# A change to a kernel

A Trainium2 kernel in raw Bass. Each change is traced through the code before it is run; then its result is given, and at the end why.

## The inputs

From the reference program:

~~~python
kernel_name = 'mk_recurrent_d1_jaxref_r8_fd75f4'
~~~

The reference program's inputs, by name, type and shape:

~~~text
L0_attn_hidden: float32 [2, 1024, 128]
L0_attn_norm1_w: float32 [128]
L0_attn_norm2_w: float32 [128]
L0_attn_g_wq: float32 [128, 128]
L0_attn_g_kv_down: float32 [128, 32]
L0_attn_g_k_up: float32 [32, 32]
L0_attn_g_v_up: float32 [32, 32]
L0_attn_g_wo: float32 [128, 128]
L0_attn_l_wq: float32 [128, 128]
L0_attn_l_wk: float32 [128, 32]
L0_attn_l_wv: float32 [128, 32]
L0_attn_l_wo: float32 [128, 128]
L0_ffn_router_weight: float32 [8, 128]
L0_ffn_router_bias: float32 [8]
L0_ffn_gate_up_proj: float32 [8, 512, 128]
L0_ffn_gate_up_proj_bias: float32 [8, 512]
L0_ffn_down_proj: float32 [8, 128, 256]
L0_ffn_down_proj_bias: float32 [8, 128]
~~~

## The kernel

This version passes the check below. Parts that the changes do not touch are left out, as marked.

~~~python
import math
import concourse.bass as bass
from concourse import mybir
from contextlib import ExitStack
B, S, D = 2, 1024, 128
T = S // 128
H, KVH, HD = 16, 4, 8
J = H // KVH
WIN = 32
E, I = 8, 256
TOPK = 4
LIMIT, ALPHA = 7.0, 1.702
LN_EPS, RMS_EPS = 1e-5, 1e-6
HEADS = H + KVH
QK = HEADS * HD
PROJ = QK + KVH * HD
PARTS = 4
QKSCALE = 64.0
EXP_SCALE = 1.0 / (QKSCALE * QKSCALE * HD ** 0.5)
MAGIC = float(0x5F3759DF)
CH = 512
NCH = S // CH
IT = I // 128
WSCALE = 32.0
ACC = WSCALE * WSCALE
SILU_MAX = ALPHA * LIMIT / (1.0 + math.exp(-ALPHA * LIMIT))
HU = NCH * E * IT
FIRST_FILLS = 53
DOWN_LAG = 3
HOLD = 3
UNITS = [(b, t, kt) for b in range(B) for t in range(T) for kt in [t] + list(range(t))]
NU, NG = len(UNITS), len(UNITS) // B
ENDS = {u: UNITS[u][0] * T + UNITS[u][1] for u in range(NU) if u + 1 == NU or UNITS[u + 1][:2] != UNITS[u][:2]}
LAG = 2
TURNS = {}
for end, tile in sorted(ENDS.items()):
    TURNS[max([end + 4] + [step + 2 * LAG + 1 for step in TURNS])] = tile
STAGES = [(b, ph) for ph in ("g", "l") for b in range(B)]
BETWEEN = range(1, 6)
HT = T // 2
HH = HT * HEADS
BLK = S // WIN
QW = 2 * WIN
VW = 16
NPAIRS = B * T // 2
Q_STEPS = ("stats", "std", "norm", "xT", "project0", "project1", "logits", "swap", "squares", "newton1",
           "newton2", "newton3", "rotate", "split", "copies", "turn", "kz")
R_STEPS = ("compare", "max", "rank", "choose", "weigh", "wT0", "wT1")
NW = (4 * E + 2 * E) // 4
NGUW = E
def schedule():
    def spread(main, side):
        out, at = [], 0
        for i, m in enumerate(main):
            to = (i + 1) * len(side) // len(main)
            out += [m] + side[at:to]
            at = to
        return out
    def flat(groups):
        return [step for group in groups for step in group]
    def Q(qh, first="stats", last="kz"):
        return [("Q", qh, k) for k in Q_STEPS[Q_STEPS.index(first):Q_STEPS.index(last) + 1]]
    def R(b, first="compare", last="wT1"):
        return [("R", b, k) for k in R_STEPS[R_STEPS.index(first):R_STEPS.index(last) + 1]]
    def G(lo, hi):
        return [("G", u) for u in range(lo, hi)]
    def result(b):
        return [("O", b * NCH + c) for c in range(NCH)]
    steps = []
    weights = [("W", n) for n in range(NW + 1)]
    lows = [("V", n) for n in range(NGUW)]
    steps += Q(0, "stats", "std") + Q(0, "norm", "xT") + [("P",)] + Q(1, "stats", "stats") + Q(0, "project0", "project1")
    steps += spread(Q(0, "swap", "squares") + Q(0, "logits", "logits") + Q(0, "newton1", "rotate"), weights[:NW])
    steps += Q(0, "split", "turn") + Q(1, "std", "norm") + weights[NW:] + [("G", -1)] + Q(1, "xT", "xT")
    between = [[] for _ in range(NU + 8)]
    def place(at, groups):
        for i, group in enumerate(groups):
            between[at + i] += group
    def one_by_one(items):
        return [[item] for item in items]
    place(0, [Q(1, "project0", "project1"), Q(1, "logits", "logits") + Q(1, "swap", "squares")] + one_by_one(Q(1, "newton1", "turn")))
    for i, low in enumerate(lows):
        place(12 + 3 * i, [[low]])
    place(10, [Q(2, "stats", "stats"), Q(2, "std", "std"), Q(2, "norm", "norm")])
    at = 13
    for qh in range(2, 6):
        if qh == 4:
            place(at, one_by_one(R(0, "wT0")))
            at += 2
        groups = one_by_one(Q(qh, "xT", "project1") + (Q(qh, "logits", "logits") if qh < 4 else []) + Q(qh, "swap", "turn"))
        place(at, groups)
        if qh >= 4:
            place(at + len(groups) + 3, [Q(qh, "kz")])
        if qh < 5:
            place(at + len(groups) - 3, one_by_one(Q(qh + 1, "stats", "norm")))
        length = len(groups)
        if qh in (3, 5):
            place(at, one_by_one(R(qh // 4, "compare", "weigh")))
        at += length
    place(at, one_by_one(R(1, "wT0")))
    for u in range(NU + 2):
        steps += [("G", u)] + between[u]
    steps += sum(between[NU + 2:], [])
    fills = []
    for n in range(B * HU + DOWN_LAG):
        fills += [("F", n, 0), ("F", n, 1)]
        g, r = divmod(n - DOWN_LAG, E * IT)
        if n >= DOWN_LAG and r == E * IT - 1:
            fills += [("Y", g, 0)]
        if n > DOWN_LAG and r == 0 and g > 0:
            fills += [("Y", g - 1, 1)]
    fills += [("Y", B * NCH - 1, 1)]
    def burst(r):
        return [("burst", r)]
    def open_bursts(steps):
        out, waiting, halves, held, hold = [], None, 0, [], 0
        for step in steps:
            kind, r, *k = step
            if kind == "burst":
                assert waiting is None and not held
                waiting = r
                continue
            if kind == "L" and (held or (k == ["values"] and (waiting == r or hold))):
                held.append(step)
                continue
            out.append(step)
            if kind != "F":
                continue
            if waiting is not None and halves:
                halves -= 1
                if not halves:
                    out += [("S", 2 * waiting + 1, half) for half in range(2)]
                    waiting, hold = None, HOLD
            elif waiting is not None and k == [0]:
                out += [("S", 2 * waiting, half) for half in range(2)]
                out += [("E", 2 * waiting + i, half) for i in range(2) for half in range(2)]
                halves = 2
            elif hold:
                hold -= 1
                if not hold:
                    out += held
                    held = []
        assert waiting is None and not held
        return out
    def pair(r):
        before, now = r > 0, r < NPAIRS
        return ([burst(r)] if now else []) + ([[("L", r - 1, "turn back")]] if before else []) + ([[("L", r, "values")]] if now else []) \
            + ([[("L", r - 1, "project")]] if before else []) + ([[("L", r, "turn")]] if now else [])
    first = one_by_one(G(NU + 2, max(TURNS) + 2 * LAG + 1)) + spread(sum([pair(r) for r in range(NPAIRS // B)], []), one_by_one(Q(6) + Q(7)))
    last = sum([pair(r) for r in range(NPAIRS // B, NPAIRS + 1)], [])
    second = last[:4] + one_by_one(result(0)) + last[4:]
    at = len(fills) * FIRST_FILLS // 100
    steps += open_bursts(flat(spread(one_by_one(fills[:at]), first)) + flat(spread(one_by_one(fills[at:]), second)))
    steps += result(B - 1)
    return steps
def gated_attention_moe_kernel(nc, hidden, n1, n2, g_wq, g_kvd, g_ku, g_vu, g_wo, l_wq, l_wk, l_wv, l_wo,
                               r_w, r_b, gu_w, gu_b, dn_w, dn_b, c32, c16, out):
    fp32, fp16, i32 = mybir.dt.float32, mybir.dt.float16, mybir.dt.int32
    ALU = mybir.AluOpType
    ACT = mybir.ActivationFunctionType
    AXX = mybir.AxisListType.X
    SCHEDULE = schedule()
    ctx = ExitStack()
    with ctx:
        def sb(name, shape, dt=fp32):
            return ctx.enter_context(nc.sbuf_tensor(name, shape, dt))
        def sem(name):
            return ctx.enter_context(nc.semaphore(name))
        k32 = sb("k32", [128, c32.shape[1]])
        ident = k32[:, 0:128]
        earlier = k32[:, 128:192]
        rope = {"g": k32[:, 192:320], "l": k32[:, 320:448]}
        on = sb("on", [128, 2, 128])
        wq_in = {"g": on[:, 0, :], "l": on[:, 1, :]}
        wkv_in = sb("wkv_in", [128, 2 * KVH * HD])
        kvd = sb("kvd", [128, 32])
        kvdT = sb("kvdT", [32, 128])
        kvu = sb("kvu", [32, 2 * KVH * HD])
        norm_w = {"g": sb("n1w", [128, 1]), "l": sb("n2w", [128, 1])}
        wproj = {"g": sb("wproj_g", [128, PROJ]), "l": sb("wproj_l", [128, PROJ])}
        wo = {"g": sb("wo_g", [128, D]), "l": sb("wo_l", [128, D])}
        rw_in = sb("rw_in", [E, D])
        rwT = sb("rwT", [128, E])
        rb = sb("rb", [128, E])
        gub_in = sb("gub_in", [4 * E, 128])
        gub = sb("gub", [128, E, 2 * IT])
        guh = sb("guh", [128, 4 * E, 128], fp16)
        gul = sb("gul", [128, 4 * E, 128], fp16)
        dnT = sb("dnT", [128, 2 * E, D])
        dnb = sb("dnb", [E, D])
        xs = sb("xs", [128, B, T, D])
        x = sb("x", [128, B, T, D])
        xT = sb("xT", [128, HT * 128])
        xh = sb("xh", [128, B, S], fp16)
        xl = sb("xl", [128, B, S], fp16)
        xsq = sb("xsq", [128, HT, D])
        wide = xsq[:, 0:2, :].rearrange("p a b -> p (a b)")[:, 0:128 + WIN]
        stats = sb("stats", [128, HT, 6])
        mv = sb("mv", [128, HT, 2])
        rs = sb("rs", [128, 2, 4, HT])
        ntmp = sb("ntmp", [128, 2, HH])
        qk = sb("qk", [128, HH, HD])
        rot = sb("rot", [128, HH, HD])
        rtmp = sb("rtmp", [128, HH, HD])
        sq = sb("sq", [128, HH, HD])
        msq = sb("msq", [128, HH])
        rn = sb("rn", [128, HH])
        stk = sb("stk", [128, HH, PARTS, HD], fp16)
        qkT = sb("qkT", [128, B, J + 1, S + WIN], fp16)
        qT = qkT[:, :, 0:J, :]
        kT = qkT[:, :, J, :]
        kz = sb("kz", [128, B, BLK, KVH * WIN], fp16)
        v = sb("v", [128, B, T, KVH, 32])
        P = sb("P", [128, 4, KVH * 512])
        vb = sb("vb", [128, B, BLK, KVH * VW])
        band = sb("band", [128, QW])
        oT = sb("oT", [128, 3, 512])
        onT = sb("onT", [128, 2, 128])
        rec = sb("rec", [128, 2, H])
        lg = sb("lg", [128, B, T, E])
        pair_gt = sb("pair_gt", [128, T * E * E])
        pair_eq = sb("pair_eq", [128, T * E * E])
        rank = sb("rank", [128, T * E])
        cw = sb("cw", [128, T, E])
        mx = sb("mx", [128, 2, T])
        wT = sb("wT", [E, B, S])
        wb = sb("wb", [128, E, CH])
        act_in = P[:, 3, :].rearrange("p (a b) -> p a b", b=CH)
        up = P[:, 2, :].rearrange("p (a b) -> p a b", b=CH)
        yT = sb("yT", [128, CH])
        YS = [pair_gt[:, :], pair_eq[:, :]]
        gu_scaled = wb[:, :, :]
        staging = P[:, :, :].rearrange("p a b -> p (a b)")
        gu_in = staging[:, 0:4 * E * 128].rearrange("p (m d) -> p m d", d=128)
        dn_in = staging[:, 4 * E * 128:6 * E * 128].rearrange("p (e i) -> p e i", i=I)
        ps = ctx.enter_context(nc.psum_tensor("ps", [128, 4096], fp32))
        def bank(i, n=1):
            return ps[:, i * 512:(i + n) * 512]
        PAIR = [bank(0, 2), bank(4, 2)]
        OB = [bank(2), bank(6)]
        M = bank(3)
        SIDE = bank(7)
        LS = [bank(0), bank(1)]
        LO = bank(2)
        LOH = KVH * VW
        RING = [bank(4), bank(5), bank(6)]
        Y = bank(7)
        def local_p(lt):
            n = lt % 4
            at = (n % 2) * 4 * J * QW
            return P[:, n // 2, at:at + 4 * J * QW].rearrange("p (a j q) -> p a j q", a=4, j=J)
        def q_banks(qh):
            if qh == 0:
                return [bank(0), bank(1), bank(2), bank(3)]
            return [SIDE if qh < 6 else LO] * 4
        w_dram = nc.dram_tensor("combine_rows", [B, E, S], fp32, kind="Internal").ap()
        s_prep = sem("projection_weights_loaded")
# ... lines 258 to 324 left out
        def _(sp):
            def load_x(b, h):
                sp.dma_start(xs[:, b, h * HT:(h + 1) * HT, :],
                             hidden[b, h * HT * 128:(h + 1) * HT * 128, :].rearrange("(t p) d -> p t d", p=128)).then_inc(s_x[2 * b + h], 16)
# ... lines 329 to 346 left out
            def v_blocks(b):
                if b == 0:
                    sp.wait_ge(s_vz, 4 * B * KVH)
                sp.wait_ge(s_pev, 4 * (B + b + 1))
                for kb in range(4):
                    for c in range(KVH):
                        sp.dma_start(vb[32 * c:32 * c + 32, b, kb:BLK:4, VW * c:VW * c + HD], v[32 * kb:32 * kb + 32, b, :, c, 0:HD]).then_inc(s_vb[b], 16)
            def broadcast(g, half):
                b, c = divmod(g, NCH)
                if g > 0:
                    sp.wait_ge(s_gw_, (g - 1) * E * IT + (half + 1) * E * IT // 2)
                es = slice(half * E // 2, (half + 1) * E // 2)
                sp.dma_start(wb[:, es, :], w_dram[b, es, c * CH:(c + 1) * CH].rearrange("(o e) s -> o e s", o=1)
                             .to_broadcast([128, E // 2, CH])).then_inc(s_wb[half], 16)
            def qkv(qh, k):
                q, h = divmod(qh, 2)
                b, ph = STAGES[q]
                if k == "turn":
                    sp.wait_ge(s_stk, qh + 1)
                    if qh == 0:
                        sp.wait_ge(s_zero, 5)
                    for t in range(HT):
                        at = (h * HT + t) * 128
                        sp.dma_start(qkT[:, b, :, at:at + 128], stk[:, t * HEADS:(t + 1) * HEADS, :, :].rearrange("p a b d -> p (a b d)"),
                                     transpose=True).then_inc(s_turn[h * HT + t], 16)
                    if ph == "l" and h == 1:
                        v_blocks(b)
            def router(b, k):
                if k == "wT1":
                    sp.wait_ge(s_wts, 2 * (b + 1))
                    sp.dma_start(w_dram[b, :, :], wT[:, b, :]).then_inc(s_wst, 16)
                    if b == 0:
                        sp.wait_ge(s_wst, 16)
                        sp.wait_ge(s_tl, NGUW)
                        for half in range(2):
                            broadcast(0, half)
            def ffn(n, part):
                if part == 1 and n % (E * IT // 2) == 0 and 0 < n <= (B * NCH - 1) * E * IT:
                    m = n // (E * IT // 2) - 1
                    if m // 2 + 1 == NCH and m % 2 == 0:
                        sp.wait_ge(s_wst, 16 * B)
                    broadcast(m // 2 + 1, m % 2)
            def result(g):
                b, c = divmod(g, NCH)
                sp.wait_ge(s_out, g + 1)
                sp.dma_start(out[b, c * CH:(c + 1) * CH, :].rearrange("(t p) d -> p t d", p=128),
                             YS[c].rearrange("p (t d) -> p t d", d=D)).then_inc(s_st, 16)
            steps = {"Q": qkv, "R": router, "F": ffn, "O": result}
            for kind, *args in SCHEDULE:
                if kind in steps:
                    steps[kind](*args)
            sp.wait_ge(s_st, B * NCH * 16)
        @block.tensor
        def _(pe):
# ... lines 401 to 404 left out
            def value_bank_evacuated():
                pe.wait_ge(s_o, B * T + values_out[0])
                if tokens_out[0]:
                    pe.wait_ge(s_xts, tokens_out[0])
                if heads_out[0]:
                    pe.wait_ge(s_pev, heads_out[0])
                if results_out[0]:
                    pe.wait_ge(s_yd, results_out[0])
# ... lines 413 to 415 left out
            def first_weights():
                pe.wait_ge(s_pe_, 2)
                nc.tensor.matmul(SIDE[:, 128:192], kvdT[:, :], kvu[:, :], start=True, stop=True).then_inc(s_pw, 1)
            def weights(n):
# ... lines 420 to 425 left out
                if n >= NW:
                    return
                if n >= 3:
                    pe.wait_ge(s_te, n - 2)
                for i in range(4):
                    m = 4 * n + i
                    src = gu_in[:, m, :] if m < 4 * E else dn_in[:, (m - 4 * E) // IT, ((m - 4 * E) % IT) * 128:((m - 4 * E) % IT + 1) * 128]
                    last = nc.tensor.transpose(RING[n % 3][:, i * 128:(i + 1) * 128], src, ident)
                last.then_inc(s_tp, 1)
            def qkv(qh, k):
                q, h = divmod(qh, 2)
                b, ph = STAGES[q]
                XT, PR0, PR1, LG = q_banks(qh)
                if k == "xT":
                    if ph == "g":
                        pe.wait_ge(s_xn, qh + 1)
                    else:
                        pe.wait_ge(s_x1, b * T + (h + 1) * HT)
                    if qh > 0:
# ... lines 445 to 456 left out
                if k in ("project0", "project1"):
                    i = int(k[-1])
                    if i == 0:
# ... lines 460 to 462 left out
                        if qh == 4:
                            pe.wait_ge(s_pe_, 7)
                    elif qh > 0:
                        pe.wait_ge(s_pev, 2 * qh + 1)
                    if qh >= 6:
# ... lines 468 to 480 left out
            def router(b, k):
                if k in ("wT0", "wT1"):
                    i = int(k[-1])
                    if i == 0:
                        pe.wait_ge(s_cw, b + 1)
                        pe.wait_ge(s_pev, 8 + 4 * b)
                        pe.wait_ge(s_lgs, 2 * B)
                    else:
                        pe.wait_ge(s_wts, 2 * b + 1)
                    for j in range(HT):
                        last = nc.tensor.transpose(SIDE[0:E, j * 128:(j + 1) * 128], cw[:, i * HT + j, :], ident)
                    last.then_inc(s_wtp, 1)
# ... lines 493 to 507 left out
            def pv(u):
                b, t, kt = UNITS[u]
                p = b * T + t
                first = kt == t
                if first and p >= 2:
                    pe.wait_ge(s_o, p - 1)
                pe.wait_ge(s_ex, 2 * u + 2)
                if first:
                    pe.wait_ge(s_mk, 2 * p + 2)
                for c in range(KVH):
                    last = nc.tensor.matmul(OB[p % 2][32 * c:32 * c + 32, :], v[:, b, kt, c, :], P[:, u % 4, c * 512:(c + 1) * 512],
                                            start=first, stop=u in ENDS)
                last.then_inc(s_pv, 1)
            def o_transpose(p):
                if p > 0:
                    pe.wait_ge(s_x1, p)
                pe.wait_ge(s_o, p + 1)
                for j in range(J):
                    last = nc.tensor.transpose(M[:, j * 128:(j + 1) * 128], oT[:, p % 3, j * 128:(j + 1) * 128], ident)
                last.then_inc(s_ot, 1)
            def on_transpose(p):
                pe.wait_ge(s_on, p + 1)
                nc.tensor.transpose(M[:, 0:128], on[:, p % 2, :], ident).then_inc(s_ont, 1)
            def project_out(p):
                pe.wait_ge(s_ons, p + 1)
                nc.tensor.matmul(M[:, 128:256], onT[:, p % 2, :], wo["g"][:, :], start=True, stop=True).then_inc(s_wo, 1)
            def global_step(u):
                if u - 2 * LAG in TURNS:
                    project_out(TURNS[u - 2 * LAG])
                if u + 1 < NU:
                    scores(u + 1, 0)
                if u - LAG in TURNS:
                    on_transpose(TURNS[u - LAG])
                if 0 <= u - 2 < NU:
                    pv(u - 2)
                if u in TURNS:
                    o_transpose(TURNS[u])
                if u + 1 < NU:
                    scores(u + 1, 1)
            def local_scores(lt, half):
                b, t = divmod(lt, T)
                n = 2 * lt + half
                if n == 0:
                    pe.wait_ge(s_ex, 2 * NU)
                else:
                    pe.wait_ge(s_lex, n - 1)
                if t == 0 and half == 0:
                    pe.wait_ge(s_kz, 2 * b + 2)
                    for i in range(T):
                        pe.wait_ge(s_turn[i], 16 * (B + b + 1))
                s = LS[n % 2]
                for i in range(2):
                    at = t * 128 + (2 * half + i) * WIN
                    last = nc.tensor.matmul(s[:, i * J * QW:(i + 1) * J * QW], kz[:, b, 4 * t + 2 * half + i, :], qT[:, b, :, at:at + QW],
                                            start=True, stop=True)
                last.then_inc(s_lsc, 1)
            def local_pv(r):
                b, t0 = divmod(2 * r, T)
                value_bank_evacuated()
                values_out[0] = r + 1
# ... lines 568 to 571 left out
                for kb in range(4):
                    n = QW if kb < 3 else WIN
                    for i in range(2):
                        lt, t = 2 * r + i, t0 + i
# ... lines 576 to 583 left out
            def local_step(r, k):
                p = B * T + r
                if k == "values":
                    local_pv(r)
                if k == "turn":
                    pe.wait_ge(s_x1, p)
                    pe.wait_ge(s_o, p + 1)
                    for j in range(J):
                        last = nc.tensor.transpose(M[:, j * 128:(j + 1) * 128], oT[:, r % 3, j * 128:(j + 1) * 128], ident)
                    last.then_inc(s_ot, 1)
                if k == "turn back":
                    pe.wait_ge(s_on, p + 1)
                    for i in range(2):
                        last = nc.tensor.transpose(M[:, i * 128:(i + 1) * 128], on[:, i, :], ident)
                    last.then_inc(s_ont, 1)
                if k == "project":
                    pe.wait_ge(s_ons, p + 1)
                    for i in range(2):
                        last = nc.tensor.matmul(M[:, 256 + i * 128:256 + (i + 1) * 128], onT[:, i, :], wo["l"][:, :], start=True, stop=True)
                    last.then_inc(s_wo, 1)
            def ffn(n, part):
                g, r = divmod(n, E * IT)
                e, i = divmod(r, IT)
                b, x0 = g // NCH, (g % NCH) * CH
                def hidden(quarter, m, done):
                    if m >= 3:
                        pe.wait_ge(s_gs if (m - 3) % 2 == 0 else s_us, (m - 3) // 2 + 1)
                    for w, src in ((guh, xh), (guh, xl), (gul, xh)):
                        last = nc.tensor.matmul(RING[m % 3], w[:, 4 * e + quarter, :], src[:, b, x0:x0 + CH],
                                                start=(w, src) == (guh, xh), stop=w is gul)
                    last.then_inc(done, 1)
                if n == 0 and part == 0:
                    pe.wait_ge(s_ex, 2 * NU)
                    pe.wait_ge(s_tl, NGUW)
                if n % HU == 0 and n < B * HU and part == 0:
                    pe.wait_ge(s_xl, 2 * b + 2)
                    pe.wait_ge(s_xh, 2 * b + 2)
                if n < B * HU and part == 0:
                    if n == 1:
                        pe.wait_ge(s_o, B * T)
                    hidden(i, 2 * n, s_g)
                if n < B * HU and part == 1:
                    hidden(IT + i, 2 * n + 1, s_u)
                if n >= DOWN_LAG and part == 1:
                    m = n - DOWN_LAG
                    g, r = divmod(m, E * IT)
                    if r == 0 and g > 0:
                        pe.wait_ge(s_ys, g)
# ... lines 632 to 634 left out
                    if r == 0:
                        c = g % NCH
                        nc.tensor.matmul(Y, dnb[:, :], wT[:, g // NCH, c * CH:(c + 1) * CH], start=True, stop=False)
                    pe.wait_ge(s_a, m + 1)
                    nc.tensor.matmul(Y, dnT[:, r, :], up[:, m % 4, :], start=False, stop=r == E * IT - 1).then_inc(s_dn, 1)
            def y_back(g, k):
                if k == 1:
                    pe.wait_ge(s_ys, g + 1)
                    value_bank_evacuated()
                    results_out[0] = g + 1
                    for i in range(CH // 128):
                        last = nc.tensor.transpose(LO[:, i * 128:(i + 1) * 128], yT[:, i * 128:(i + 1) * 128], ident)
                    last.then_inc(s_yt, 1)
            steps = {"P": first_weights, "Q": qkv, "R": router, "G": global_step, "S": local_scores, "L": local_step, "F": ffn, "Y": y_back,
                     "W": weights}
            for kind, *args in SCHEDULE:
                if kind in steps:
                    steps[kind](*args)
        @block.scalar
        def _(act):
            def weights(n):
                if n >= NW:
                    return
                act.wait_ge(s_tp, n + 1)
                if n < NGUW:
                    nc.scalar.activation(gu_scaled[:, n, :], RING[n % 3], ACT.Copy, scale=WSCALE)
                    nc.scalar.activation(guh[:, 4 * n:4 * n + 4, :].rearrange("p a b -> p (a b)"), RING[n % 3], ACT.Copy,
                                         scale=WSCALE).then_inc(s_te, 1)
                else:
                    m = 4 * (n - NGUW)
                    nc.scalar.activation(dnT[:, m:m + 4, :].rearrange("p a b -> p (a b)"), RING[n % 3], ACT.Copy,
                                         scale=1.0 / (ALPHA * ACC)).then_inc(s_te, 1)
            def qkv(qh, k):
                q, h = divmod(qh, 2)
                b, ph = STAGES[q]
                banks = q_banks(qh)
                if k == "xT":
                    if qh in BETWEEN:
                        return
                    act.wait_ge(s_xtp, qh + 1)
                    if qh > 0:
# ... lines 676 to 682 left out
            def router(b, k):
                if k == "rank":
                    act.wait_ge(s_lx, b + 1)
                    if b > 0:
                        act.wait_ge(s_wts, 2 * b)
                    nc.scalar.activation(cw[:, :, :], lg[:, b, :, :], ACT.Exp).then_inc(s_le, 1)
            def global_step(u):
                if 0 <= u < NU:
                    for part in range(2):
                        act.wait_ge(s_sc, 2 * u + part + 1)
                        if part == 0 and u >= 4:
                            act.wait_ge(s_pv, u - 3)
                        nc.scalar.activation(P[:, u % 4, part * 1024:(part + 1) * 1024], PAIR[part], ACT.Exp,
                                             scale=EXP_SCALE).then_inc(s_ex, 1)
            def local_job(lt, half):
                b = lt // T
                if lt == 0 and half == 0:
                    act.wait_ge(s_pv, NU)
                if lt >= 4 and half == 0:
                    act.wait_ge(s_lpv, (lt - 3) // 2 + 1)
                n = 2 * lt + half
                act.wait_ge(s_lsc, n + 1)
                nc.scalar.activation(local_p(lt)[:, 2 * half:2 * half + 2, :, :].rearrange("p a j q -> p (a j q)"), LS[n % 2],
                                     ACT.Exp, scale=EXP_SCALE).then_inc(s_lex, 1)
            def local_step(r, k):
                if k == "values":
                    act.wait_ge(s_lpv, r + 1)
                    act.wait_ge(s_ot, B * T + r - 2)
                    nc.scalar.activation(oT[:, r % 3, :], LO, ACT.Copy).then_inc(s_o, 1)
            def ffn(n, part):
                e, i = (n // IT) % E, n % IT
                if n < B * HU and part == 0:
                    act.wait_ge(s_g, n + 1)
                    if n == 0:
                        act.wait_ge(s_pv, NU)
                    if n >= 4:
                        act.wait_ge(s_a, n - 3)
                    nc.scalar.activation(act_in[:, n % 4, :], RING[(2 * n) % 3], ACT.Silu, scale=ALPHA / ACC,
                                         bias=gub[:, e, i:i + 1]).then_inc(s_gs, 1)
            def y_back(g, k):
                if k == 0:
                    act.wait_ge(s_dn, (g + 1) * E * IT)
                    nc.scalar.activation(yT[:, :], Y, ACT.Copy).then_inc(s_ys, 1)
                else:
                    c = g % NCH
                    act.wait_ge(s_yt, g + 1)
                    if g == 0:
# ... lines 730 to 732 left out
                    nc.scalar.activation(YS[c], LO, ACT.Tanh,
                                         scale=0.5).then_inc(s_yth, 1)
            steps = {"Q": qkv, "R": router, "G": global_step, "E": local_job, "L": local_step, "F": ffn, "Y": y_back, "W": weights}
            for kind, *args in SCHEDULE:
                if kind in steps:
                    steps[kind](*args)
        @block.gpsimd
        def _(pool):
            linked = [0]
            def link(ins):
                ins.then_inc(s_plink, 1)
                linked[0] += 1
                pool.wait_ge(s_plink, linked[0])
# ... lines 746 to 752 left out
            def clear_v_blocks(n):
                at = slice(n * BLK // 4, (n + 1) * BLK // 4)
                for b in range(B):
                    link(nc.gpsimd.memset(vb[:, b, at, :], 0.0))
                    for c in range(KVH):
                        ones = nc.gpsimd.memset(vb[32 * c:32 * c + 32, b, at, VW * c + HD:VW * c + HD + 1], 1.0)
                        ones.then_inc(s_vz, 1)
                        pool.wait_ge(s_vz, (n * B + b) * KVH + c + 1)
            def band_mask():
                link(nc.gpsimd.memset(wide[:, :], 1.0))
                link(nc.gpsimd.affine_select(out=wide[:, :], in_=wide[:, :], compare_op=ALU.is_ge, fill=0.0, base=0,
                                             pattern=[[1, 128 + WIN]], channel_multiplier=-1))
                link(nc.gpsimd.affine_select(out=wide[:, :], in_=wide[:, :], compare_op=ALU.is_ge, fill=0.0, base=WIN - 1,
                                             pattern=[[-1, 128 + WIN]], channel_multiplier=1))
                for c in range(4):
                    link(nc.gpsimd.tensor_copy(band[32 * c:32 * c + 32, :], wide[32 * c:32 * c + 32, 32 * c:32 * c + QW]))
# ... lines 769 to 783 left out
            def global_step(u):
                if u == 6:
                    band_mask()
                if 8 <= u < 12:
                    clear_v_blocks(u - 8)
                if 0 <= u < NU and UNITS[u][1] == UNITS[u][2]:
                    for part in range(2):
                        pool.wait_ge(s_ex, 2 * u + part + 1)
                        p = P[:, u % 4, part * 1024:(part + 1) * 1024].rearrange("p (h q) -> p h q", q=128)
                        nc.gpsimd.affine_select(out=p, in_=p, compare_op=ALU.is_ge, fill=0.0, base=0,
                                                pattern=[[0, 8], [1, 128]], channel_multiplier=-1).then_inc(s_mk, 1)
            def local_job(lt, half):
                pool.wait_ge(s_lex, 2 * lt + half + 1)
                p = local_p(lt)[:, 2 * half:2 * half + 2, :, :].rearrange("p a j q -> p (a j) q")
                inside = band[:, :].rearrange("p (o q) -> p o q", o=1).to_broadcast([128, 2 * J, QW])
                nc.gpsimd.tensor_tensor(p, p, inside, ALU.mult).then_inc(s_lmk, 1)
            def low_weights(n):
                pool.wait_ge(s_te, n + 1)
                nc.gpsimd.tensor_tensor(gul[:, 4 * n:4 * n + 4, :].rearrange("p a b -> p (a b)"), gu_scaled[:, n, :],
                                        guh[:, 4 * n:4 * n + 4, :].rearrange("p a b -> p (a b)"), ALU.subtract).then_inc(s_tl, 1)
            steps = {"Q": qkv, "G": global_step, "E": local_job, "V": low_weights}
            for kind, *args in SCHEDULE:
                if kind in steps:
                    steps[kind](*args)
        @block.vector
        def _(dve):
            linked = [0]
            def link(ins):
                ins.then_inc(s_link, 1)
                linked[0] += 1
                dve.wait_ge(s_link, linked[0])
            def rsqrt(y, x, n, newton=(0, 1, 2)):
                t0, t1 = ntmp[:, 0, 0:n], ntmp[:, 1, 0:n]
                if 0 in newton:
                    link(nc.vector.tensor_scalar(y.bitcast(i32), x.bitcast(i32), -0.5, MAGIC, ALU.mult, ALU.add))
                for _ in newton:
                    link(nc.vector.scalar_tensor_tensor(t0, y, -0.5, y, ALU.mult, ALU.mult))
                    link(nc.vector.tensor_tensor(t1, t0, x, ALU.mult))
                    link(nc.vector.scalar_tensor_tensor(y, t1, 1.5, y, ALU.add, ALU.mult))
            def bcast(ap, n):
                m = ap.shape[1]
                return ap.rearrange("p (m o) -> p m o", o=1).to_broadcast([128, m, n])
            def projection_weights(ph):
                return nc.vector.tensor_scalar(wproj[ph][:, 0:H * HD].rearrange("p (j c d) -> p j c d", j=J, c=KVH),
                                               wq_in[ph].rearrange("p (c j d) -> p j c d", j=J, c=KVH),
                                               norm_w[ph][:, 0:1], None, ALU.mult)
            def weights(n):
                if n == NW:
                    dve.wait_ge(s_pw, 4)
                    bT = SIDE[:, 256:256 + 4 * E].rearrange("p (e m) -> p e m", m=4)
                    nc.vector.tensor_scalar(gub[:, :, 0:IT], bT[:, :, 0:IT], ALPHA, None, ALU.mult).then_inc(s_pe_, 1)
                    nc.vector.tensor_scalar(gub[:, :, IT:2 * IT], bT[:, :, IT:2 * IT], ACC, ACC, ALU.mult, ALU.add).then_inc(s_pe_, 1)
                    dve.wait_ge(s_att, 6 * 16)
                    projection_weights("l")
                    nc.vector.tensor_scalar(wproj["l"][:, H * HD:PROJ], wkv_in[:, :], norm_w["l"][:, 0:1], None, ALU.mult) \
                        .then_inc(s_pe_, 1)
            def qkv(qh, k):
                q, h = divmod(qh, 2)
                b, ph = STAGES[q]
                banks = q_banks(qh)
                ts = range(h * HT, (h + 1) * HT)
                if k == "stats" and ph == "g":
                    dve.wait_ge(s_x[qh], 16)
                    for i, t in enumerate(ts):
                        last = nc.vector.bn_stats(stats[:, i, :], xs[:, b, t, :])
                    link(last)
                    for i in range(HT):
                        last = nc.vector.bn_aggr(mv[:, i, :], stats[:, i, :])
                    link(last)
                    link(nc.vector.tensor_scalar(rs[:, qh % 2, 2, :], mv[:, :, 1], LN_EPS, None, ALU.add))
                    link(nc.vector.reciprocal(rs[:, qh % 2, 3, :], rs[:, qh % 2, 2, :]))
                    link(nc.vector.tensor_tensor(rs[:, qh % 2, 3, :], rs[:, qh % 2, 3, :], mv[:, :, 1], ALU.mult))
                    link(nc.vector.tensor_scalar(rs[:, qh % 2, 3, :], rs[:, qh % 2, 3, :], RMS_EPS, None, ALU.add))
                if k == "std" and ph == "g":
                    rsqrt(rs[:, qh % 2, 0:2, :].rearrange("p a t -> p (a t)"), rs[:, qh % 2, 2:4, :].rearrange("p a t -> p (a t)"), 2 * HT)
                if k == "norm" and ph == "g":
                    for i, t in enumerate(ts):
                        last = nc.vector.tensor_scalar(x[:, b, t, :], xs[:, b, t, :], mv[:, i, 0:1], rs[:, qh % 2, 0, i:i + 1],
                                                       ALU.subtract, ALU.mult)
# ... lines 863 to 894 left out
                if k in ("swap", "squares"):
                    w = 0 if k == "swap" else 1
                    if qh > 0 and w == 0:
                        dve.wait_ge(s_rot, qh)
# ... lines 899 to 930 left out
                if k == "kz" and ph == "l":
                    for t in range(HT):
                        dve.wait_ge(s_turn[h * HT + t], 16 * (q + 1))
                    at = h * HT * 128
                    for c in range(KVH):
                        last = nc.vector.tensor_copy(kz[32 * c:32 * c + 32, b, 4 * h * HT:4 * (h + 1) * HT, WIN * c:WIN * (c + 1)],
                                                     kT[32 * c:32 * c + 32, b, at:at + HT * 128].rearrange("p (n k) -> p n k", k=WIN))
                    last.then_inc(s_kz, 1)
                if ph == "g":
                    if k == "logits":
                        dve.wait_ge(s_lg, qh + 1)
                        rbb = rb[:, :].rearrange("p (o e) -> p o e", o=1).to_broadcast([128, HT, E])
                        nc.vector.tensor_tensor(lg[:, b, h * HT:(h + 1) * HT, :], banks[3][:, 0:HT * E].rearrange("p (t e) -> p t e", e=E),
                                                rbb, ALU.add).then_inc(s_lgs, 1)
                    if k == ("turn" if qh == 0 else "logits"):
                        dve.wait_ge(s_xh, qh + 1)
                        at = slice(h * HT * 128, (h + 1) * HT * 128)
                        nc.vector.scalar_tensor_tensor(xl[:, b, at], xT[:, :], WSCALE, xh[:, b, at], ALU.mult, ALU.subtract).then_inc(s_xl, 1)
            def router(b, k):
                lgf = lg[:, b, :, :].rearrange("p t e -> p (t e)")
                gt, eq = pair_gt[:, :], pair_eq[:, :]
                if k == "compare":
# ... lines 953 to 957 left out
                    link(nc.vector.tensor_tensor(cube(eq), other, mine, ALU.is_equal))
                if k == "max":
                    link(nc.vector.tensor_reduce(mx[:, 0, :], lg[:, b, :, :], AXX, ALU.max))
                    nc.vector.tensor_tensor(lg[:, b, :, :], lg[:, b, :, :], bcast(mx[:, 0, :], E), ALU.subtract).then_inc(s_lx, 1)
                if k == "rank":
                    before = earlier.rearrange("p (o e) -> p o e", o=1).to_broadcast([128, T, E * E])
                    rows = eq.rearrange("p (t e) -> p t e", t=T)
                    link(nc.vector.tensor_tensor(rows, rows, before, ALU.mult))
                    link(nc.vector.tensor_tensor(gt, gt, eq, ALU.add))
                if k == "choose":
# ... lines 968 to 979 left out
            def o_normalise(p):
                dve.wait_ge(s_ot, p + 1)
                o = M.rearrange("p (j c d) -> p j c d", j=J, c=KVH)
                link(nc.vector.reciprocal(rec[:, p % 2, :].rearrange("p (j c) -> p j c", j=J), o[:, :, :, HD]))
                nc.vector.tensor_tensor(on[:, p % 2, :].rearrange("p (c j d) -> p j c d", c=KVH, j=J), o[:, :, :, 0:HD],
                                        rec[:, p % 2, :].rearrange("p (j c o) -> p j c o", j=J, o=1).to_broadcast([128, J, KVH, HD]),
                                        ALU.mult).then_inc(s_on, 1)
            def on_evacuate(p):
                dve.wait_ge(s_ont, p + 1)
                nc.vector.tensor_copy(onT[:, p % 2, :], M[:, 0:128]).then_inc(s_ons, 1)
            def residual(p):
                dve.wait_ge(s_wo, p + 1)
                xt = x[:, p // T, p % T, :]
                nc.vector.tensor_tensor(xt, M[:, 128:256], xt, ALU.add).then_inc(s_x1, 1)
            def global_step(u):
                if u - 2 * LAG in TURNS:
                    residual(TURNS[u - 2 * LAG])
                if u - LAG in TURNS:
                    on_evacuate(TURNS[u - LAG])
                if u in TURNS:
                    o_normalise(TURNS[u])
                if u - 2 in ENDS:
                    p = ENDS[u - 2]
                    dve.wait_ge(s_pv, u - 1)
                    nc.vector.tensor_copy(oT[:, p % 3, :], OB[p % 2]).then_inc(s_o, 1)
            def local_step(r, k):
                p = B * T + r
                b, t0 = divmod(2 * r, T)
                if k == "turn":
                    dve.wait_ge(s_ot, p + 1)
                    o = M.rearrange("p (j i c d) -> p j i c d", j=J, i=2, c=KVH)
# ... lines 1011 to 1015 left out
                    last.then_inc(s_on, 1)
                if k == "turn back":
                    dve.wait_ge(s_ont, p + 1)
                    nc.vector.tensor_copy(onT[:, :, :].rearrange("p a b -> p (a b)"), M[:, 0:256]).then_inc(s_ons, 1)
                if k == "project":
                    dve.wait_ge(s_wo, p + 1)
                    xt = x[:, b, t0:t0 + 2, :].rearrange("p a d -> p (a d)")
                    nc.vector.tensor_tensor(xt, M[:, 256:512], xt, ALU.add).then_inc(s_x1, 1)
            def ffn(n, part):
                if n < B * HU and part == 1:
                    e, i = (n // IT) % E, n % IT
                    dve.wait_ge(s_u, n + 1)
                    if n == 0:
                        dve.wait_ge(s_pv, NU)
                    if n >= 4:
                        dve.wait_ge(s_dn, n - 3)
                    nc.vector.tensor_scalar(up[:, n % 4, :], RING[(2 * n + 1) % 3], gub[:, e, IT + i:IT + i + 1], ACC * (1.0 + LIMIT),
                                            ALU.add, ALU.min).then_inc(s_us, 1)
                if 1 <= n <= B * HU and part == 0:
                    m = n - 1
                    g, r = divmod(m, E * IT)
                    if r % (E * IT // 2) == 0:
                        dve.wait_ge(s_wb[2 * r // (E * IT)], 16 * (g + 1))
                    dve.wait_ge(s_gs, m + 1)
                    a = act_in[:, m % 4, :]
                    nc.vector.scalar_tensor_tensor(a, a, SILU_MAX, wb[:, r // IT, :], ALU.min, ALU.mult).then_inc(s_gw_, 1)
                    dve.wait_ge(s_gw_, m + 1)
                    dve.wait_ge(s_us, m + 1)
                    nc.vector.scalar_tensor_tensor(up[:, m % 4, :], up[:, m % 4, :], ACC * (1.0 - LIMIT), a, ALU.max, ALU.mult).then_inc(s_a, 1)
            def y_back(g, k):
                if k == 1:
                    c = g % NCH
                    dve.wait_ge(s_yth, g + 1)
                    y = YS[c]
                    nc.vector.scalar_tensor_tensor(y, y, 1.0, LO, ALU.add, ALU.mult).then_inc(s_yd, 1)
            def result(g):
                b, c = divmod(g, NCH)
                ts = slice(c * CH // 128, (c + 1) * CH // 128)
                part = lambda a: a.rearrange("p t d -> p (t d)")
                y = YS[c]
                dve.wait_ge(s_x1, B * T + (b * T + (c + 1) * CH // 128) // 2)
                dve.wait_ge(s_yd, g + 1)
                link(nc.vector.scalar_tensor_tensor(y, y, 0.5, part(x[:, b, ts, :]), ALU.mult, ALU.mult))
                nc.vector.tensor_tensor(y, y, part(xs[:, b, ts, :]), ALU.add).then_inc(s_out, 1)
            def first_weights():
                dve.wait_ge(s_pw, 2)
                nc.vector.tensor_copy(kvdT[:, :], SIDE[0:32, 0:128]).then_inc(s_pe_, 1)
                nc.vector.tensor_copy(rwT[:, :], SIDE[:, 192:192 + E]).then_inc(s_pe_, 1)
                projection_weights("g").then_inc(s_pe_, 1)
                dve.wait_ge(s_pw, 3)
                nc.vector.tensor_scalar(wproj["g"][:, H * HD:PROJ], SIDE[:, 128:192], norm_w["g"][:, 0:1], None, ALU.mult).then_inc(s_pe_, 1)
            steps = {"P": first_weights, "Q": qkv, "R": router, "G": global_step, "L": local_step, "F": ffn, "Y": y_back,
                     "W": weights, "O": result}
            for kind, *args in SCHEDULE:
                if kind in steps:
                    steps[kind](*args)
_INS = ["L0_attn_hidden", "L0_attn_norm1_w", "L0_attn_norm2_w", "L0_attn_g_wq", "L0_attn_g_kv_down", "L0_attn_g_k_up",
        "L0_attn_g_v_up", "L0_attn_g_wo", "L0_attn_l_wq", "L0_attn_l_wk", "L0_attn_l_wv", "L0_attn_l_wo",
        "L0_ffn_router_weight", "L0_ffn_router_bias", "L0_ffn_gate_up_proj", "L0_ffn_gate_up_proj_bias",
        "L0_ffn_down_proj", "L0_ffn_down_proj_bias"]
def _constants():
    import numpy as np
    f = np.float32
    parts = [np.eye(128, dtype=f), np.tile(np.tril(np.ones((E, E), f), -1).reshape(1, -1), (128, 1))]
    for base in (1000000.0, 10000.0):
        inv = (f(1.0) / f(base) ** (np.arange(0, HD, 2, dtype=f) / f(HD))).astype(f)
        ang = np.arange(S, dtype=f)[:, None] * inv[None, :]
        cos, sin = np.cos(ang), np.sin(ang)
        for a in (np.stack([cos, cos], -1), np.stack([-sin, sin], -1)):
            parts.append(a.reshape(T, 128, HD).transpose(1, 0, 2).reshape(128, T * HD).astype(f))
    return np.ascontiguousarray(np.concatenate(parts, 1)), np.eye(128, dtype=np.float16)
def kernel(**inputs):
    import numpy as _np
# ... lines 1089 to 1094 left out
    for name, a in [(n, _np.ascontiguousarray(inputs[n])) for n in _INS] + [("const32", c32), ("const16", c16)]:
        arrays[f"in_{name}_dram"] = a
        args.append(nc.dram_tensor(f"in_{name}_dram", a.shape, _mybir.dt.from_np(a.dtype), kind="ExternalInput").ap())
    args.append(nc.dram_tensor("out_0_dram", (B, S, D), _mybir.dt.float32, kind="ExternalOutput").ap())
    gated_attention_moe_kernel(nc, *args)
    r = _run(nc, [arrays], core_ids=[0])
    return r.results[0]["out_0_dram"]
~~~

## The check

Each version is built for the chip and then run in the instruction-level simulator with its race detector on. The run must end, and the outputs must be finite and agree with the reference within bounds. A version can fail by a data race, a semaphore race, a deadlock, NaN or inf, wrong values, a read of memory that it has not written, or a refusal by the build. The simulator fills memory that was never written with NaN and refuses most reads of bytes that still belong to an earlier tile. The race detector takes semaphore waits and drains, with what follows from them, as order. Queue order serves between TensorE's matmuls and transposes, except in the row-tile case below; on another engine it does not order a compute instruction's write after an earlier compute instruction's read, whatever the distance. It also counts as data races, when nothing orders them, two engines on one PSUM bank and 32-partition quadrant, reads included; two matmuls from different row tiles of one tiling mode into one bank and quadrant; and two Pool instructions in which different Q7 cores both read or both write the same 16 partitions, the cores being counted from each operand's start partition. A wait on an engine's compute instruction covers its earlier compute instructions. Most reads of SBUF or PSUM bytes last written under another tensor's name are refused, padding included.

## Change 1, to the kernel above

~~~diff
--- before.py
+++ after.py
@@ -117,7 +117,7 @@
         for step in steps:
             kind, r, *k = step
             if kind == "burst":
-                assert waiting is None and not held
+                assert waiting is None
                 waiting = r
                 continue
             if kind == "L" and (held or (k == ["values"] and (waiting == r or hold))):
@@ -137,9 +137,9 @@
                 halves = 2
             elif hold:
                 hold -= 1
-                if not hold:
-                    out += held
-                    held = []
+            elif held and held[0] != ("L", waiting, "values"):
+                out.append(held.pop(0))
+                hold = 1
         assert waiting is None and not held
         return out
     def pair(r):
@@ -148,10 +148,10 @@
             + ([[("L", r - 1, "project")]] if before else []) + ([[("L", r, "turn")]] if now else [])
     first = one_by_one(G(NU + 2, max(TURNS) + 2 * LAG + 1)) + spread(sum([pair(r) for r in range(NPAIRS // B)], []), one_by_one(Q(6) + Q(7)))
     last = sum([pair(r) for r in range(NPAIRS // B, NPAIRS + 1)], [])
-    second = last[:4] + one_by_one(result(0)) + last[4:]
+    second = last[:4] + one_by_one(result(0)) + last[4:17] + one_by_one(result(1)[:1]) + last[17:] + 5 * [[]]
     at = len(fills) * FIRST_FILLS // 100
     steps += open_bursts(flat(spread(one_by_one(fills[:at]), first)) + flat(spread(one_by_one(fills[at:]), second)))
-    steps += result(B - 1)
+    steps += result(B - 1)[1:]
     return steps
 def gated_attention_moe_kernel(nc, hidden, n1, n2, g_wq, g_kvd, g_ku, g_vu, g_wo, l_wq, l_wk, l_wv, l_wo,
                                r_w, r_b, gu_w, gu_b, dn_w, dn_b, c32, c16, out):
~~~

### Trace

1. The hunks.
 - Hunk 1: `open_bursts` accepts a burst while `held` is non-empty.
 - Hunk 2: held "L" steps leave one at a time, with `hold = 1` after each, and never `("L", waiting, "values")` first. This moves PE, ACT and DVE work on LO, M, oT, on, x and their semaphores s_lpv, s_o, s_ot, s_on, s_x1.
 - Hunk 3: `("O", 2)` moves into `second` after `last[16]`, and five empty groups are added. This touches YS[0], x, xs, s_x1, s_yd, s_out.
 - Hunk 4: only `("O", 3)` stays at the end.

2. Sizes. E*IT = 16 and B*HU = 64, so `fills` has 134 F and 8 Y, 142 in all. `at = 142*53//100 = 75`. Index 75 is Y(1,1). F(n,0) is at 2n+4 for n = 36..50, Y(2,0) is 106, F(51) is 107 and 108, Y(2,1) is 109, and F(n,0) is at 2n+6 from n = 52, up to F(66,1) at 139.
 `last` has 5+5+5+5+2 = 22 groups, so `second` has 22+2+1+5 = 30. `spread` puts group k after fill 74+ceil(67(k+1)/30).

3. First part, with 10 G groups and 52 others over 75 fills. Burst 0 follows fill 13 and opens at 14. L0 values is held, then released at 20; L0 turn leaves at 22, before burst 1 (after 22, opened at 24). Does E(3) find `s_lpv, r` satisfied? L0 values precedes it, so yes. Bursts 2 and 3 open at 42 and 60 with nothing held, and L1 to L3 values go out directly at 30, 47 and 65. This part is in order.

4. Second part, start. Burst 4 follows 77 and opens at 78; the second S pair comes at 80 and hold = 3. L4 values arrives after 81 and is held; L3 project arrives after 83 and is held behind it. Fill 83 brings hold to 0, 84 releases L4 values, 86 releases L3 project. O0 follows 86 and O1 follows 88. Does O1 have its `s_x1`? It needs 16 + 8//2 = 20, reached by L3 project, which is now ahead of it. That holds.

5. Burst 5 follows 92, opens at 94, closes at 96. L5 values (after 97), L4 project (99) and L5 turn (101) are held and leave at 100, 102 and 104. Burst 6 follows 104. E(11) needs s_lpv 5, given by L4 values at 84. This also closes.

6. Burst 6 opens at 107 (F(51,0)). L5 turn back goes directly after 106. L6 values arrives after 108 with `waiting == r` and is held. Fill 110 closes the burst and sets hold = 3. L5 project arrives after 110 and L6 turn after 112; both queue because `held` is non-empty. Fills 111 to 113 bring hold to 0, and 114 releases L6 values with hold = 1. Fill 115 takes hold to 0.

7. Burst 7 follows 115 with `held` = [L5 project, L6 turn], which the old assertion would have refused. Fill 116 is F(55,0), so the branch `elif waiting is not None and k == [0]` is taken rather than the release. E(15) needs s_lpv 7, and L6 values is out at 114. Fills 117 and 118 count down `halves`; L6 turn back joins `held` after 117; 118 sets hold = 3; 119 makes it 2.

8. Group k = 19 is O2, placed after 74+ceil(67*20/30) = 74+45 = 119. Its kind is "O", so `open_bursts` appends it at once. L5 project is still held; hold goes 1 at 120, 0 at 121, and fill 122 releases it. Is that order harmful on DVE? `result(2)` has b = 1, c = 0, and waits `dve.wait_ge(s_x1, B * T + (b * T + (c + 1) * CH // 128) // 2)`, that is 16 + 12//2 = 22.

9. What has s_x1 reached? `residual` gives 16, and `local_step(r, "project")` one per pair. Projects 0 to 4 precede O2, giving 21. The 22nd is L5 project, whose `.then_inc(s_x1, 1)` is a DVE instruction behind this wait in the same DVE queue. The Trainium skill describes each engine as having its own instruction stream, and the ordering used here is only that a later instruction cannot run past the stream's own wait. The DVE never passes.

10. Other places. Y(2,1) at 109 precedes O2, so `s_yd` 3 would be met. The remaining held steps leave by 136, before fill 139, so the final assertion `waiting is None and not held` holds and the build is not stopped there. O3 at the end has all eight projects before it. Left-out lines in `local_pv`, `qkv` and `y_back` cannot supply the increment, since the printed x1 increments are each tied to a residual written to x.

11. Weighing. The self-wait on s_x1 is fixed by the static schedule and met on every timing. PE, ACT and SP then stall for work that the DVE should do. The forecast is a deadlock at `("O", 2)`.

Verdict before the run: it deadlocks (chance of passing: 3 in 100).

### Result

The version deadlocked.

~~~text
DeadlockException: Deadlock detected!
simulate(): machine quiescent with 11 timeline(s) still parked — deadlock:
  Core 0: DVE waits for an instruction of its own.
  Core 0: DVE is stuck at I-4977 (EventSemaphore, just before kernel.py:1058): residual_added (Sem167) is 21 and must be >= 22. DVE I-4996 (TensorTensor, kernel.py:1023) would add 1, but comes 12 instructions after this wait, on the same engine; 2 more instructions would add to it.
  Core 0: PE is stuck at I-2332 (Matmult, kernel.py:612): up_evacuated (Sem172) is 57 and must be >= 58. DVE I-4989 (TensorScalarPtr, kernel.py:1032) would add 1, but comes 8 instructions after I-4977, where DVE is stuck; 6 more instructions would add to it.
  Core 0: SP is stuck at I-179 (DMACopy, kernel.py:392): result_ready (Sem179) is 2 and must be >= 3. DVE I-4980 (TensorTensor, kernel.py:1059) would add 1, but comes 2 instructions after I-4977, where DVE is stuck; 1 more instruction would add to it.
  Core 0: ACT is stuck at I-3137 (EventSemaphore, just before kernel.py:720): gate_done (Sem168) is 59 and must be >= 60. PE I-2334 (Matmult, kernel.py:612) would add 1, but comes 2 instructions after I-2332, where PE is stuck; 4 more instructions would add to it.
  Core 0: PL is stuck at I-5084 (EventSemaphore, just after kernel.py:799): barrier_Pool_Activation_PE_
~~~

## Trying a fix

Steps 8 and 9 found this fault: DVE's wait for residual_added at 22, where it is 21, is the s_x1 wait of ("O", 2), while L5 project, held until fill 122, adds the next one behind it. The blocked PE, SP and ACT waits follow. The Pool line is cut.

~~~diff
--- before.py
+++ after.py
@@ -149,5 +149,5 @@
     first = one_by_one(G(NU + 2, max(TURNS) + 2 * LAG + 1)) + spread(sum([pair(r) for r in range(NPAIRS // B)], []), one_by_one(Q(6) + Q(7)))
     last = sum([pair(r) for r in range(NPAIRS // B, NPAIRS + 1)], [])
-    second = last[:4] + one_by_one(result(0)) + last[4:17] + one_by_one(result(1)[:1]) + last[17:] + 5 * [[]]
+    second = last[:4] + one_by_one(result(0)) + last[4:19] + one_by_one(result(1)[:1]) + last[19:] + 5 * [[]]
     at = len(fills) * FIRST_FILLS // 100
     steps += open_bursts(flat(spread(one_by_one(fills[:at]), first)) + flat(spread(one_by_one(fills[at:]), second)))
~~~

("O", 2) becomes group 21, after fill 124, behind the release of L5 project at 122, so s_x1 reaches 22. L7 values and L6 project enter the held queue after fills 119 and 121, but held steps still leave in the same order, the last at 136. The remaining risk is a left-out s_st wait before Y(3,1) that the earlier store of result 2 might race; the passing kernel's two overlapping stores make that unlikely. Chance of passing: 88 in 100.

The patched version passed the check.

The run confirms that with O2 after fill 124 every check is met; the patched version was not run on a chip. The patch cures the fault: O2 now follows the increment it needs and still leaves before the end, five fills later than the change put it. `last[4:18]` would put it after 121, too early. Another place is `open_bursts`, holding "O" steps behind `held`; that was not run. The forecast's worry about `s_st` was a guess at left-out lines; no run tested it alone.

## Why change 1 failed

A wait holds back everything behind it in its engine's queue, so the increments it counts must come from instructions ahead of it in that queue, or from instructions elsewhere that do not depend on anything behind the wait. Before the change both results of b = 1 came after every fill and every "L" step, so no delay in `held` could reach them. The rule comes from code and message; the Trainium skill calls the VectorE queue strict FIFO, so a chip would hang too.

The trace in hindsight. The forecast was right, by the right cause: steps 6 to 9 decided it. The message also gives s_us as 57, which matches O2 after F(56,1), fill 119.

Step 3 is false in one point: "Does E(3) find `s_lpv, r` satisfied?" There is no such wait for E(3), since `if lt >= 4 and half == 0` skips lt = 3.

The fill numbers of steps 6 to 9 recount. Step 10 dismisses the left-out lines from the printed increments of s_x1, and the message confirms it by naming I-4996. The patched version passed, so no second fault stood behind this one.

To carry over. When a static schedule delays some steps in a queue but lets others pass, recompute each engine's final emission order and check that every wait's count is reached by increments ahead of it on that same engine, or by instructions elsewhere that do not depend on anything behind the wait. Another engine may wait for such work later, after it has issued the increment.
